# Two-layer decoder with linear and latent attention, cross attention, routed experts

A Trainium2 kernel in Tile, and a series of changes to it. Each change is traced through the code, then its result is given.

`l0_attention` walks 32 token tiles in eight groups of four: the generator `front` normalises a group, projects queries, keys and values and prepares `G.rec`, while `scores`, `state` and `weighted` compute causal linear attention for one tile at a time. Operations are first recorded through `planned`, and `Plan.issue` then emits them from one list in which an op follows everything in its `before`. Rings of SBUF and PSUM tiles give each tag a fixed number of slots, two for `wk`, `pp` and `pm` here, and the plan places a tile's first write after the last use of the tile that many places back. Later phases run cross attention, routed experts and a second attention layer in the same way, and then a quantised feed-forward in `l1_ffn`, which opens no `planned` block of its own. Accesses to the same tile are ordered by dependency tracking, and the residual stream stays in the resident tiles `E.xs`.

## The inputs

The reference program's inputs, by name, type and shape:

~~~text
x: float32 [16, 256, 256]
ctx_1024: float32 [16, 77, 256]
mask_Bx1xSxS2_ff0: float32 [16, 1, 256, 77]
mask_SxS2_ik0: int32 [256, 77]
L0_attn_Wq: float32 [256, 256]
L0_attn_Wk: float32 [256, 256]
L0_attn_Wv: float32 [256, 256]
L0_attn_Wo: float32 [256, 256]
L0_attn_bo: float32 [256]
L0_xattn_wq: float32 [256, 16, 16]
L0_xattn_wk: float32 [256, 16, 16]
L0_xattn_wv: float32 [256, 16, 16]
L0_xattn_wo: float32 [16, 16, 256]
L0_ffn_gate_w: float32 [16, 256]
L0_ffn_w1: float32 [16, 256, 512]
L0_ffn_w2: float32 [16, 512, 256]
L1_attn_Wq: float32 [512, 256]
L1_attn_Wkv_down: float32 [64, 256]
L1_attn_Wk_up: float32 [512, 64]
L1_attn_Wv_up: float32 [512, 64]
L1_attn_Wo: float32 [256, 512]
L1_xattn_Wq: float32 [256, 256]
L1_xattn_bq: float32 [256]
L1_xattn_Wk: float32 [256, 256]
L1_xattn_bk: float32 [256]
L1_xattn_Wv: float32 [256, 256]
L1_xattn_bv: float32 [256]
L1_xattn_Wo: float32 [256, 256]
L1_xattn_bo: float32 [256]
L1_ffn_w_gate: float32 [768, 256]
L1_ffn_w_up: float32 [768, 256]
L1_ffn_w_down: float32 [256, 768]
~~~

## The kernel

This version passes the check below. Parts that the changes do not touch are left out, as marked.

~~~python
from contextlib import ExitStack, contextmanager
from types import SimpleNamespace
import concourse.bass as bass
import concourse.tile as tile
from concourse import bass_isa, mybir
from concourse._compat import with_exitstack
from concourse.masks import make_identity
F32 = mybir.dt.float32
I32 = mybir.dt.int32
U32 = mybir.dt.uint32
AF = mybir.ActivationFunctionType
ALU = mybir.AluOpType
AX = mybir.AxisListType
PSUM = bass.MemoryType.PSUM
DRAM = bass.MemoryType.DRAM
P = 128
B, S, D = 16, 256, 256
S2 = 77
NT = B * S // P
NG = NT // 4
KD = D // P
H0 = 16
# ... lines 23 to 25 left out
NE = 16
DFF = 512
CAP = int(1.25 * B * S * 2 / NE)
NROW = NE * CAP
CT = CAP // P
NR = NROW // P
IFF = 768
MI = IFF // P
MAGIC = 12582912.0
QMAX = 32767.0
class Plan:
    COPY = ("vector", "scalar")
    CHANGE = {
# ... lines 39 to 42 left out
    def __init__(self, tc, near=150):
# ... lines 44 to 46 left out
        for name in ("tensor", "vector", "scalar", "gpsimd", "sync"):
            setattr(self, name, Engine(self, name))
    def ring(self, pool, bufs):
        return Ring(self, pool, bufs)
    @contextmanager
# ... lines 52 to 56 left out
    @contextmanager
    def urgent(self, by):
        self.shift += by
        yield
        self.shift -= by
    @contextmanager
    def after(self, ns):
        old, self.start = self.start, ns
        yield
        self.start = old
# ... lines 67 to 103 left out
    def issue(self):
        self.link()
        ops, after = self.ops, {}
        for op in ops:
            op.left = len(op.before)
            op.ready = op.start
            for b in op.before:
                after.setdefault(b, []).append(op)
        free = {e: 0.0 for e in ("tensor", "vector", "scalar", "gpsimd", "sync")}
        last = "all"
        waiting = {op.index: op for op in ops if not op.left}
        order = []
        while waiting:
            best = {}
            for op in waiting.values():
# ... lines 119 to 121 left out
                start = max(start, op.ready)
                for n, call in enumerate(op.calls if op.choice else op.calls[:1]):
                    begin = max(start, free[call.engine])
                    if call.engine == "tensor":
# ... lines 126 to 151 left out
            for t in op.tiles:
# ... lines 153 to 155 left out
                tile.end = max(tile.end, op.end)
            for nxt in after.get(index, ()):
                nxt.left -= 1
                same = engine == "tensor" == nxt.calls[0].engine
# ... lines 160 to 164 left out
        self.span = max(op.end for op in order)
        with self.tc.manual_schedule():
            for op in order:
                for call in op.calls:
# ... lines 169 to 192 left out
class Ring:
    def __init__(self, plan, pool, bufs):
        self.plan, self.pool, self.bufs, self.made = plan, pool, bufs, {}
    def tile(self, shape, dtype, *, name, tag=None, bufs=None):
        kw = {"bufs": bufs} if bufs else {}
        tag = tag or name
        ap = self.pool.tile(shape, dtype, name=name, tag=tag, **kw)
        made = self.made.setdefault(tag, [])
        n = bufs or self.bufs
        record = SimpleNamespace(name=ap.tensor.name, started=False, users=0, end=0.0)
        record.prior = made[-1] if made else None
        record.older = made[-n] if len(made) >= n else None
        made.append(record)
        self.plan.tiles[ap.tensor.name] = record
        return ap
class Homes:
    def __init__(self, pool):
        self.pool, self.n = pool, 0
    def tile(self, shape, dtype, *, name, tag=None):
        self.n += 1
        return self.pool.tile(shape, dtype, name=f"{name}_{self.n}")
class Engine:
    def __init__(self, plan, name):
        self.plan, self.name = plan, name
# ... lines 217 to 300 left out
def make_env(ctx, tc, ins, out):
    nc = tc.nc
    E = SimpleNamespace(tc=tc, nc=nc, ins=ins, out=out, flip=0)
    const = ctx.enter_context(tc.tile_pool(name="const", bufs=1))
    E.const = const
    E.ident = const.tile([P, P], F32, name="ident")
    make_identity(nc, E.ident)
    E.neghalf = const.tile([P, 4], F32, name="neghalf")
    nc.gpsimd.memset(E.neghalf, -0.5)
    E.eps = const.tile([P, 4], F32, name="eps")
    nc.gpsimd.memset(E.eps, 1e-5)
    rpool = ctx.enter_context(tc.tile_pool(name="resident", bufs=1))
    E.xs = [rpool.tile([P, D], F32, name=f"x{i}", tag=f"x{i}") for i in range(NT)]
    return E
def load_x(E, tiles):
    xin = E.ins["x"].rearrange("b (t p) d -> (b t) p d", p=P)
    for i in tiles:
        E.nc.sync.dma_start(E.xs[i], xin[i])
def load_weight(E, pool, name, rows=P):
    src = E.ins[name]
    k, m = src.shape
    t = pool.tile([rows, k // rows, m], F32, name="w_" + name, tag="w_" + name)
    E.nc.sync.dma_start(t, src.rearrange("(k p) m -> p k m", p=rows))
    return t
def load_row(E, pool, name, rows=P):
    src = E.ins[name]
    t = pool.tile([rows, src.shape[0]], F32, name="r_" + name, tag="r_" + name)
# ... lines 328 to 338 left out
def layernorm(E, pool, tiles, outs):
    nc = E.nc
    n = len(tiles)
    mv = pool.tile([P, 4, 2], F32, name="ln_mv", tag="ln_mv")
    for a, i in enumerate(tiles):
        st = pool.tile([P, 6], F32, name="ln_st", tag="ln_st")
        nc.vector.bn_stats(st, E.xs[i])
        nc.vector.bn_aggr(mv[:, a, :], st)
    rstd = pool.tile([P, 4], F32, name="ln_rstd", tag="ln_rstd")
    nc.gpsimd.tensor_tensor(rstd[:, :n], mv[:, :n, 1], E.eps[:, :n], ALU.add)
    nc.gpsimd.tensor_tensor(rstd[:, :n], rstd[:, :n], E.neghalf[:, :n], ALU.pow)
    for a, i in enumerate(tiles):
        nc.vector.tensor_scalar(
            outs[a], E.xs[i], mv[:, a, 0:1], rstd[:, a : a + 1], ALU.subtract, ALU.mult
        )
def layernorm_act(E, pool, tiles, outs):
    nc = E.nc
    n = len(tiles)
    mv = pool.tile([P, 4, 2], F32, name="la_mv", tag="la_mv")
    for a, i in enumerate(tiles):
        st = pool.tile([P, 6], F32, name="la_st", tag="la_st")
        nc.vector.bn_stats(st, E.xs[i])
        nc.vector.bn_aggr(mv[:, a, :], st)
    rstd = pool.tile([P, 4], F32, name="la_rstd", tag="la_rstd")
    nc.gpsimd.tensor_tensor(rstd[:, :n], mv[:, :n, 1], E.eps[:, :n], ALU.add)
    nc.gpsimd.tensor_tensor(rstd[:, :n], rstd[:, :n], E.neghalf[:, :n], ALU.pow)
    shift = pool.tile([P, 4], F32, name="la_shift", tag="la_shift")
    nc.vector.scalar_tensor_tensor(
        shift[:, :n], mv[:, :n, 0], -1.0, rstd[:, :n], ALU.mult, ALU.mult
    )
    for a, i in enumerate(tiles):
        nc.scalar.activation(
            outs[a], E.xs[i], AF.Identity, bias=shift[:, a : a + 1], scale=rstd[:, a : a + 1]
        )
def transpose_group(E, psum, hs, hT):
    nc = E.nc
    for k in range(KD):
        ps = psum.tile([P, 512], F32, name="ps_ht", tag="pp")
        for a in range(4):
            nc.tensor.transpose(ps[:, a * P : (a + 1) * P], hs[a][:, k * P : (k + 1) * P], E.ident)
        evac(E, hT[:, k, :], ps)
def matmul_k(E, ps, lhs, rhs):
    last = len(lhs) - 1
    for n, (a, b) in enumerate(zip(lhs, rhs, strict=True)):
        E.nc.tensor.matmul(ps, a, b, start=n == 0, stop=n == last)
def project_T(E, psum, w, m, hT, rows=P):
    ps = psum.tile([P, 512], F32, name="ps_pr", tag="pp")
# ... lines 386 to 392 left out
def head_halves(E, pool):
    nc = E.nc
    ones = pool.tile([P, 4], F32, name="hh_ones")
    nc.gpsimd.memset(ones, 1.0)
    sel = pool.tile([P, 4], F32, name="hh_sel")
    nc.gpsimd.affine_select(sel, ones, [[-32, 4]], ALU.is_ge, 0.0, base=0, channel_multiplier=1)
    nc.gpsimd.affine_select(sel, sel, [[32, 4]], ALU.is_ge, 0.0, base=15, channel_multiplier=-1)
    even = pool.tile([P, 1], F32, name="hh_even")
    nc.vector.tensor_reduce(even, sel, AX.X, ALU.add)
    odd = pool.tile([P, 1], F32, name="hh_odd")
    nc.vector.tensor_scalar(odd, even, -1.0, 1.0, ALU.mult, ALU.add)
    return even, odd
def l0_attention(E, W, X, own):
    tc = E.tc
    with ExitStack() as ctx, planned(E) as nc:
        c1 = ctx.enter_context(tc.tile_pool(name="la_c", bufs=1))
        wk = nc.ring(ctx.enter_context(tc.tile_pool(name="la_w", bufs=2)), 2)
        w3 = nc.ring(ctx.enter_context(tc.tile_pool(name="la_w3", bufs=3)), 3)
        pp = nc.ring(ctx.enter_context(tc.tile_pool(name="la_pp", bufs=2, space=PSUM)), 2)
        psc = nc.ring(ctx.enter_context(tc.tile_pool(name="la_sc", bufs=2, space=PSUM)), 2)
        pm = nc.ring(ctx.enter_context(tc.tile_pool(name="la_pm", bufs=2, space=PSUM)), 2)
        with nc.after(4000):
            ones = c1.tile([P, S], F32, name="la_ones")
            nc.gpsimd.memset(ones, 1.0)
            tri = c1.tile([P, P], F32, name="la_tri")
# ... lines 418 to 420 left out
            diag = c1.tile([P, 8, DH0], F32, name="la_diag")
# ... lines 422 to 429 left out
            vz = [[c1.tile([P, 8, 4, DH0], F32, name=f"la_v{r}{a}") for a in range(4)] for r in range(2)]
        for n, ring in enumerate(vz):
            with nc.after(6000 + 14000 * n):
                for t in ring:
                    nc.vector.memset(t, 0.0)
        def phi(out, ps):
            n = out.shape[1]
            e = w3.tile([P, 512], F32, name="phi_e", tag="phi_e", bufs=2)
            nc.scalar.activation(e[:, :n], ps, AF.Relu, scale=-1.0)
            nc.scalar.activation(e[:, :n], e[:, :n], AF.Exp, scale=-1.0)
            nc.vector.scalar_tensor_tensor(out, ps, 0.0, e[:, :n], ALU.max, ALU.add)
        def front(g):
            G = SimpleNamespace(qT=[], qz=[], kT=[], va=vz[g % 2])
            ready[g] = G
            hs = [wk.tile([P, D], F32, name=f"h{a}", tag=f"h{a}") for a in range(4)]
            layernorm_act(E, wk, [4 * g + a for a in range(4)], hs)
            with nc.urgent(-100):
                for a in range(4):
                    x = E.xs[4 * g + a]
                    nc.gpsimd.tensor_tensor(x, x, W.bo0, ALU.add)
            yield
            hT = wk.tile([P, KD, 512], F32, name="hT", tag="hT")
            transpose_group(E, pp, hs, hT)
            yield
            for m in range(KD):
                t = wk.tile([P, 512], F32, name=f"la_k{m}", tag=f"la_k{m}")
# ... lines 456 to 458 left out
            for m in range(KD):
                t = wk.tile([P, 512], F32, name=f"la_q{m}", tag=f"la_q{m}")
                phi(t, project_T(E, pp, W.q0, m, hT))
                G.qT.append(t)
                z = wk.tile([P, 2, 512], F32, name=f"la_z{m}", tag=f"la_z{m}")
# ... lines 464 to 466 left out
                if m == 0:
                    G.rec = wk.tile([P, KD, 512], F32, name="la_rec", tag="la_rec")
                z = G.rec[:, m, :]
                for s in range(2):
                    c = slice(s * S, (s + 1) * S)
# ... lines 472 to 476 left out
            for a in range(4):
                cols = slice(a * P, (a + 1) * P)
                ps = pp.tile([P, 512], F32, name="ps_v", tag="pp")
# ... lines 480 to 487 left out
                if a >= 4 - KD:
                    z = G.rec[:, a - 4 + KD, :]
                    ps = pp.tile([P, 512], F32, name="ps_den", tag="pp")
# ... lines 491 to 496 left out
        def scores(i):
            G, cols = ready[i // 4], slice(i % 4 * P, (i % 4 + 1) * P)
            sc = [psc.tile([P, 2, 512], F32, name="ps_sc", tag="sc") for _ in range(2)]
            with nc.together():
                for m in range(KD):
                    for j in range(4):
                        rows = slice(32 * j, 32 * j + 32)
                        nc.tensor.matmul(
                            sc[j // 2][:, j % 2, m * 2 * P : (m + 1) * 2 * P], G.kT[m][rows, cols],
                            G.qz[m][rows, :, cols], start=True, stop=True,
                        )
            at = []
            for jp in range(2):
                t = w3.tile([P, 2, 4, P], F32, name="la_at", tag="la_at", bufs=4)
                nc.vector.tensor_tensor(
                    t, sc[jp].rearrange("p j (n q) -> p j n q", n=4),
                    tri.unsqueeze(1).unsqueeze(1).to_broadcast([P, 2, 4, P]), ALU.mult,
                )
                at.append(t)
            return at
        def state(i):
            G, cols = ready[i // 4], slice(i % 4 * P, (i % 4 + 1) * P)
            ps = pm.tile([P, 512], F32, name="ps_st", tag="pm")
            for m in range(KD):
                nc.tensor.transpose(ps[:, m * P : (m + 1) * P], G.kT[m][:, cols], E.ident)
            kn = w3.tile([P, D], F32, name="la_kn", tag="la_kn", bufs=2)
# ... lines 523 to 529 left out
            t = w3.tile([P, KD, P], F32, name="la_s", tag="la_s", bufs=2)
# ... lines 531 to 537 left out
        def weighted(i, at):
            G, a = ready[i // 4], i % 4
            cols = slice(a * P, (a + 1) * P)
            second = a % 2 == 1
            pr = pm.tile([P, 512], F32, name="ps_av", tag="pm")
            yield
            if second:
                for m in range(KD):
                    nc.tensor.matmul(
                        pr[:, m * P : (m + 1) * P], G.state[:, m, :], G.qT[m][:, cols],
                        start=m == 0, stop=False, skip_group_check=True,
                    )
            with nc.together():
                for m in range(KD):
                    for par in range(2):
                        for j in range(4):
                            nc.tensor.matmul(
                                pr[32 * j : 32 * j + 32, m * P : (m + 1) * P],
                                G.va[a][:, 4 * m + j, 2 * par : 2 * par + 2, :].rearrange(
                                    "p r e -> p (r e)"
                                ),
                                at[j // 2][:, j % 2, 2 * m + par, :],
                                start=m + par == 0 and not second, stop=par == 1,
                                skip_group_check=True,
                            )
            aT = w3.tile([P, D], F32, name="la_aT", tag="la_aT", bufs=2)
            nc.vector.tensor_tensor(
                aT.rearrange("p (m q) -> p m q", m=KD),
                pr[:, :D].rearrange("p (m q) -> p m q", m=KD), G.rec[:, :, cols], ALU.mult,
            )
            yield
            matmul_k(
                E, pr[:, D:], [aT[:, m * P : (m + 1) * P] for m in range(KD)],
                [W.o0[:, m, :] for m in range(KD)],
            )
            nc.vector.tensor_tensor(E.xs[i], E.xs[i], pr[:, D:], ALU.add)
            yield
        ready = {}
# ... lines 576 to 584 left out
        def ahead():
            cross_consts(E, W, X, own)
            yield
            for g in range(2):
                yield from cross_keys(E, W, X, g, own, pp)
                yield from cross_queries(E, W, X, g, wk, own, pp)
        for i in range(NT):
# ... lines 592 to 594 left out
            if i == NT - 4:
                f = ahead()
            if i + 1 < NT:
                held = scores(i + 1)
                if a % 2:
# ... lines 600 to 606 left out
            if a == 3:
                step(f)
                if i + 5 < NT:
                    f = front(i // 4 + 2)
                    step(f)
            step(st)
        step(f, 20)
def l0_router(E, W, r1, wk, w3, psum):
    tc, nc = E.tc, E.nc
    R = SimpleNamespace()
    R.xd = W.dram.tile([NROW, D], F32, name="moe_x")
    R.yd = W.dram.tile([NROW + 1, D], F32, name="moe_y")
    R.slot = W.route.tile([P, NT, 2], I32, name="slot")
    R.wgt = W.route.tile([P, NT, 2], F32, name="wgt")
    R.writes = []
    zero = r1.tile([P, D], F32, name="rt_zero")
# ... lines 623 to 629 left out
    ones = r1.tile([P, P], F32, name="rt_ones")
    nc.gpsimd.memset(ones, 1.0)
    before = r1.tile([P, P], F32, name="rt_before")
    nc.gpsimd.affine_select(before, ones, [[1, P]], ALU.is_gt, 0.0, base=0, channel_multiplier=-1)
    count_i = r1.tile([P, NE], I32, name="rt_ci")
    nc.gpsimd.iota(count_i, [[1, NE]], base=0, channel_multiplier=0)
    count = r1.tile([P, NE], F32, name="rt_count")
    nc.vector.tensor_copy(count, count_i)
    hits_before = w3.tile([P, 5, NE], F32, name="rt_cum", tag="rt_cum")
# ... lines 639 to 645 left out
    def take(i0, n=4, later=300):
        some = range(n)
        hs = [wk.tile([P, D], F32, name=f"rh{a}", tag=f"rh{a}") for a in some]
        layernorm_act(E, wk, [i0 + a for a in some], hs)
        yield
        hT = wk.tile([P, KD, 512], F32, name="rhT", tag="rhT", bufs=1)
        for k in range(KD):
            ps = psum.tile([P, 512], F32, name="ps_rt", tag="pp")
# ... lines 654 to 659 left out
        pl = psum.tile([P, 4, NE], F32, name="ps_logit", tag="pp")
# ... lines 661 to 665 left out
        prob = w3.tile([P, 4, NE], F32, name="rt_prob", tag="rt_prob")
# ... lines 667 to 671 left out
        top = w3.tile([P, 4, 8], F32, name="rt_top", tag="rt_top")
        sel = w3.tile([P, 4, 8], U32, name="rt_sel", tag="rt_sel")
# ... lines 674 to 676 left out
        expert = w3.tile([P, 2, 4, 1], F32, name="rt_expert", tag="rt_expert")
# ... lines 678 to 681 left out
        hot = w3.tile([P, 2, 4, NE], F32, name="rt_hot", tag="rt_hot")
# ... lines 683 to 687 left out
        hits = w3.tile([P, 4, NE], F32, name="rt_hits", tag="rt_hits")
        hits = hits[:, :n]
        nc.vector.tensor_tensor(hits, hot[:, 0], hot[:, 1], ALU.add)
        cum = w3.tile([P, 5, NE], F32, name="rt_cum", tag="rt_cum")
# ... lines 692 to 696 left out
        pr = psum.tile([P, 4, NE], F32, name="ps_rank", tag="pp")
# ... lines 698 to 708 left out
        rank = w3.tile([P, 2, 4, 1], F32, name="rt_rank", tag="rt_rank")[:, :, :n]
        nc.vector.tensor_reduce(rank, hot, AX.X, ALU.add)
        valid = w3.tile([P, 2, 4, 1], F32, name="rt_valid", tag="rt_valid")[:, :, :n]
        nc.vector.tensor_scalar(valid, rank, float(CAP), None, ALU.is_lt)
        s = w3.tile([P, 2, 4, 1], F32, name="rt_slot", tag="rt_slot")[:, :, :n]
# ... lines 714 to 720 left out
        for a in some:
            if a == 2:
                yield
            for k in range(2):
                with nc.urgent(-later):
                    nc.gpsimd.indirect_dma_start(
                        out=R.xd[:, :],
# ... lines 728 to 732 left out
        both = w3.tile([P, 4, 1], F32, name="rt_both", tag="rt_both")
# ... lines 734 to 742 left out
def cross_consts(E, W, X, pool):
    nc = E.nc
    quarter = pool.tile([P, 2, 4], F32, name="lx_quarter")
# ... lines 746 to 752 left out
    X.sel = pool.tile([P, 4], F32, name="lx_sel")
    nc.vector.tensor_tensor(X.sel, quarter[:, 0, :], quarter[:, 1, :], ALU.add)
    X.vz = [pool.tile([S2, 16, 4, DH0], F32, name=f"lx_v{n}") for n in range(2)]
    for t in X.vz:
        nc.gpsimd.memset(t, 0.0)
def cross_keys(E, W, X, g, own, pp):
# ... lines 759 to 761 left out
    for m in range(KD):
        ps = pp.tile([P, 512], F32, name="ps_k", tag="pp")
# ... lines 764 to 768 left out
        t = own.tile([P, 2, 4, S2], F32, name=f"lx_k{m}", tag=f"lx_k{m}")
# ... lines 770 to 779 left out
    ps = pp.tile([P, 2, D], F32, name="ps_v", tag="pp")
# ... lines 781 to 786 left out
    nc.copy(
        X.vz[g % 3][:, :, ::3, :],
        ps[:S2].rearrange("p b (r h e) -> p (b r) h e", h=2, e=DH0),
    )
    yield
def cross_queries(E, W, X, g, wk, own, pp):
    nc = E.nc
    masks = E.ins["mask_Bx1xSxS2_ff0"].rearrange("b o (t p) k -> p (b o t) k", p=P)
    G = SimpleNamespace(qT=[])
    X.ready[g] = G
    G.bias = own.tile([P, 4, S2], F32, name="lx_bias", tag="lx_bias")
    nc.sync.dma_start(G.bias, masks[:, 4 * g : 4 * g + 4, :])
    hs = [wk.tile([P, D], F32, name=f"h{a}", tag=f"h{a}") for a in range(4)]
    layernorm(E, wk, [4 * g + a for a in range(4)], hs)
    yield
    hT = wk.tile([P, KD, 512], F32, name="hT", tag="hT")
    for k in range(KD):
        ps = pp.tile([P, 512], F32, name="ps_ht", tag="pp")
# ... lines 805 to 810 left out
    for m in range(KD):
        ps = project_T(E, pp, W.xq0, m, hT)
        t = own.tile([P, 512], F32, name=f"lx_q{m}", tag=f"lx_q{m}")
# ... lines 814 to 816 left out
def l0_cross(E, W, X, raw, made):
    tc = E.tc
    Q = 4
    with ExitStack() as ctx, planned(E) as nc:
        c1 = ctx.enter_context(tc.tile_pool(name="lx_c", bufs=1))
        wk = nc.ring(ctx.enter_context(tc.tile_pool(name="lx_w", bufs=2)), 2)
        w3 = nc.ring(ctx.enter_context(tc.tile_pool(name="lx_w3", bufs=3)), 3)
        pp = nc.ring(ctx.enter_context(tc.tile_pool(name="lx_pp", bufs=3, space=PSUM)), 3)
        psc = nc.ring(ctx.enter_context(tc.tile_pool(name="lx_sc", bufs=2, space=PSUM)), 2)
        pm = nc.ring(ctx.enter_context(tc.tile_pool(name="lx_pm", bufs=1, space=PSUM)), 1)
        third = c1.tile([S2, 16, 4, DH0], F32, name="lx_v2")
        nc.gpsimd.memset(third, 0.0)
        X.vz.append(third)
        R = l0_router(E, W, c1, wk, w3, pp)
        def scores(i):
            G, a = X.ready[i // 4], i % 4
            cols = slice(a * P, (a + 1) * P)
            sums = w3.tile([P, KD, 8], F32, name="lx_sum", tag="lx_sum")
            filled = []
            for m in range(KD):
                sc = psc.tile([P, 2, 512], F32, name="ps_sc", tag="sc")
                with nc.together():
                    for r in range(2):
                        rows = slice(64 * r, 64 * r + 64)
                        nc.tensor.matmul(
                            sc[:, r, : Q * S2], G.qT[m][rows, cols],
                            X.keyed[i // 4][m][rows, i % 4 // 2, :, :].rearrange("p n k -> p (n k)"),
                            start=True, stop=True,
                        )
                filled.append(sc)
            weights = []
            for m in range(KD):
                s = w3.tile([P, 8, S2], F32, name="lx_s", tag="lx_s", bufs=4)
                nc.vector.tensor_tensor(
                    s.rearrange("p (r n) k -> p r n k", r=2),
                    filled[m][:, :, : Q * S2].rearrange("p r (n k) -> p r n k", n=Q),
                    G.bias[:, a, :].unsqueeze(1).unsqueeze(1).to_broadcast([P, 2, Q, S2]),
                    ALU.add,
                )
                mx = w3.tile([P, 8, 1], F32, name="lx_mx", tag="lx_mx")
                nc.vector.tensor_reduce(mx, s, AX.X, ALU.max)
                nc.gpsimd.tensor_tensor(s, s, mx.to_broadcast([P, 8, S2]), ALU.subtract)
                nc.scalar.activation(s, s, AF.Exp)
                nc.vector.tensor_reduce(sums[:, m, :], s, AX.X, ALU.add)
                weights.append(s)
            rec = w3.tile([P, H0], F32, name="lx_rec", tag="lx_rec")
            nc.vector.reciprocal(rec, sums.rearrange("p m n -> p (m n)"))
            wide = w3.tile([P, H0, DH0], F32, name="lx_wide", tag="lx_wide")
            nc.gpsimd.tensor_copy(wide, rec.unsqueeze(2).to_broadcast([P, H0, DH0]))
            return weights, wide
        def weighted(i, held):
            weights, wide = held
            vb = X.vz[i // 4 % 3]
            r0 = 8 * (i % 4 // 2)
            sT = {}
            for m in range(KD):
                for par in range(2):
                    pt = pp.tile([P, 512], F32, name="ps_pt", tag="pp")
                    for j in range(4):
                        nc.tensor.transpose(
                            pt[:S2, j * P : (j + 1) * P], weights[m][:, 2 * j + par, :], E.ident
                        )
                    t = w3.tile([S2, 4, P], F32, name="lx_sT", tag="lx_sT", bufs=4)
                    nc.copy(t.rearrange("p n q -> p (n q)"), pt[:S2])
                    sT[m, par] = t
                yield
            pr = pm.tile([P, 512], F32, name="ps_rec", tag="pm")
            for m in range(KD):
                nc.tensor.transpose(
                    pr[:, D + m * P : D + (m + 1) * P],
                    wide[:, 8 * m : 8 * m + 8, :].rearrange("p h e -> p (h e)"), E.ident,
                )
            with nc.together():
                for m in range(KD):
                    for par in range(2):
                        for j in range(4):
                            nc.tensor.matmul(
                                pr[32 * j : 32 * j + 32, m * P : (m + 1) * P],
                                vb[:, r0 + 4 * m + j, 2 * par : 2 * par + 2, :].rearrange(
                                    "p r e -> p (r e)"
                                ),
                                sT[m, par][:, j, :], start=par == 0, stop=par == 1,
                                skip_group_check=True,
                            )
            rT = w3.tile([P, D], F32, name="lx_rT", tag="lx_rT", bufs=2)
            nc.copy(rT, pr[:, D:])
            aT = w3.tile([P, D], F32, name="lx_aT", tag="lx_aT", bufs=2)
            nc.vector.tensor_tensor(aT, pr[:, :D], rT, ALU.mult)
            yield
            matmul_k(
                E, pr[:, D:], [aT[:, m * P : (m + 1) * P] for m in range(KD)],
                [W.xo0[:, m, :] for m in range(KD)],
            )
            nc.vector.tensor_tensor(E.xs[i], E.xs[i], pr[:, D:], ALU.add)
            yield
        none = iter(())
# ... lines 913 to 916 left out
        f = kv = route = last = none
        for i in range(NT):
            g, a = divmod(i, 4)
            mine = weighted(i, held)
# ... lines 921 to 949 left out
        V = SimpleNamespace()
# ... lines 951 to 954 left out
def cross_weights(E, R, pool, tp, psum):
    nc = E.nc
    SC = (D // 16) ** -0.5
    bq, bk, bv = R.vec
    wqT, wkT, wvT = R.wqT, R.wkT, R.wvT
    on = pool.tile([P, 2, S2], F32, name="cx_on")
    nc.vector.tensor_scalar(on, R.mask, 0.0, None, ALU.not_equal)
    drop = pool.tile([P, 2, S2], F32, name="cx_drop")
    nc.vector.tensor_scalar(drop, on, -1.0, 1e9, ALU.add, ALU.mult)
    wqk = pool.tile([P, KD, D], F32, name="cx_wqk")
    wvo = pool.tile([P, KD, D], F32, name="cx_wvo")
    for t, lhs, rhs, scale in ((wqk, wkT, wqT, SC), (wvo, wvT, R.xo, 1.0)):
        ps = psum.tile([P, KD, D], F32, name="ps_ww", tag="pp")
# ... lines 968 to 973 left out
    rows_q = tp.tile([P, KD, P], F32, name="cx_bqr")
    rows_v = tp.tile([P, KD, S2], F32, name="cx_bvr")
    nc.vector.tensor_scalar(rows_q, bq.unsqueeze(2).to_broadcast([P, KD, P]), SC, None, ALU.mult)
    nc.vector.tensor_copy(rows_v, bv.unsqueeze(2).to_broadcast([P, KD, S2]))
    ps = psum.tile([P, 8], F32, name="ps_b", tag="pp")
# ... lines 979 to 992 left out
    wb = pool.tile([P, KD, P], F32, name="cx_wb")
    nc.vector.tensor_copy(wb, ps[:, 0:2].unsqueeze(2).to_broadcast([P, KD, P]))
    shift = pool.tile([P, 5], F32, name="cx_shift")
    nc.vector.tensor_scalar(shift[:, 2:4], ps[:, 2:4], SC, None, ALU.mult)
    nc.vector.tensor_copy(shift[:, 4:5], ps[:, 4:5])
    ps = psum.tile([P, D], F32, name="ps_bv", tag="pp")
# ... lines 999 to 1001 left out
    vb = pool.tile([S2, D], F32, name="cx_vb")
    nc.vector.tensor_tensor(vb, ps[:S2], R.bo, ALU.add)
    return SimpleNamespace(on=on, drop=drop, wqk=wqk, wvo=wvo, wb=wb, shift=shift, vb=vb)
def l0_gather(E, pool, routed, i):
# ... lines 1006 to 1008 left out
    for k in range(2):
        yg = pool.tile([P, D], F32, name="ex_yg", tag="ex_yg")
# ... lines 1011 to 1022 left out
def l1_tokens(E, W, F, V, routed):
    tc = E.tc
    GK = 4 * S2
    MH = H1 * DH1 // P
    aq, wvo, down = V.latent
    X = V.cross
    with ExitStack() as ctx, planned(E) as nc:
        wk = nc.ring(ctx.enter_context(tc.tile_pool(name="l1_w", bufs=2)), 2)
        w3 = nc.ring(ctx.enter_context(tc.tile_pool(name="l1_w3", bufs=3)), 3)
        pp = nc.ring(ctx.enter_context(tc.tile_pool(name="l1_pp", bufs=4, space=PSUM)), 4)
        psc = nc.ring(ctx.enter_context(tc.tile_pool(name="l1_sc", bufs=2, space=PSUM)), 2)
        back = nc.ring(ctx.enter_context(tc.tile_pool(name="l1_back", bufs=6)), 6)
        def normed(g, some=range(4)):
            hs = [wk.tile([P, D], F32, name=f"h{a}", tag=f"h{a}") for a in range(len(some))]
            layernorm(E, wk, [4 * g + a for a in some], hs)
            return hs
        def turned(hs, hT):
            n = len(hs) * P
            for k in range(KD):
                ps = pp.tile([P, 512], F32, name="ps_ht", tag="pp")
# ... lines 1043 to 1047 left out
        def front(g):
# ... lines 1049 to 1052 left out
            hT = wk.tile([P, KD, 512], F32, name="hT", tag="hT")
# ... lines 1054 to 1056 left out
            F1.latT = wk.tile([P, 512], F32, name="sa_latT", tag="sa_latT")
            nc.copy(F1.latT, ps)
            yield
            for m in range(MH):
                ps = project_T(E, pp, aq, m, hT)
                t = wk.tile([P, 512], F32, name=f"sa_q{m}", tag=f"sa_q{m}")
                nc.copy(t, ps)
                F1.qT.append(t)
                if m == 0:
                    ps = pp.tile([P, 4, DH1], F32, name="ps_lat", tag="pp")
# ... lines 1067 to 1071 left out
                    F1.lat = wk.tile([P, 4, DH1], F32, name="sa_lat", tag="sa_lat")
                    nc.copy(F1.lat, ps)
                yield
        def front_by_sequence(g):
            F1 = SimpleNamespace(qT=[])
            ready[g] = F1
            hT = wk.tile([P, KD, 512], F32, name="hT", tag="hT")
            F1.latT = wk.tile([P, 512], F32, name="sa_latT", tag="sa_latT")
            F1.lat = wk.tile([P, 4, DH1], F32, name="sa_lat", tag="sa_lat")
            for m in range(MH):
                F1.qT.append(wk.tile([P, 512], F32, name=f"sa_q{m}", tag=f"sa_q{m}"))
            for b in range(2):
# ... lines 1084 to 1088 left out
                hs = [wk.tile([P, D], F32, name=f"h{a}", tag=f"h{a}") for a in range(2)]
                layernorm(E, wk, tiles, hs)
                for k in range(KD):
                    ps = pp.tile([P, 512], F32, name="ps_ht", tag="pp")
# ... lines 1093 to 1097 left out
                for w, m, t in [(down, 0, F1.latT)] + [(aq, m, F1.qT[m]) for m in range(MH)]:
                    ps = pp.tile([P, 512], F32, name="ps_pr", tag="pp")
# ... lines 1100 to 1104 left out
                ps = pp.tile([P, 4, DH1], F32, name="ps_lat", tag="pp")
# ... lines 1106 to 1110 left out
        def scores(i):
            F1 = ready[i // 4]
            a = i % 4
            cols = slice(a * P, (a + 1) * P)
            first = a - a % 2
            keys = slice(first * P, first * P + S)
            top = w3.tile([P, H1], F32, name="sa_top", tag="sa_top")
            sums = w3.tile([P, H1], F32, name="sa_sum", tag="sa_sum")
            weights = []
            for mp in range(2):
                sc = psc.tile([P, 2, 2, S], F32, name="ps_sc", tag="sc")
                with nc.together():
                    for mm in range(2):
                        for r in range(2):
                            rows = slice(64 * r, 64 * r + 64)
                            nc.tensor.matmul(
                                sc[:, r, mm, :], F1.qT[2 * mp + mm][rows, cols],
                                F1.latT[rows, keys], start=True, stop=True,
                            )
                nc.vector.tensor_reduce(
                    top[:, 4 * mp : 4 * mp + 4].rearrange("p (mm r) -> p r mm", r=2),
                    sc, AX.X, ALU.max, negate=True,
                )
                e = w3.tile([P, 4, S], F32, name="sa_e", tag="sa_e", bufs=4)
                for n in range(4):
                    h = 4 * mp + n
                    nc.scalar.activation(
                        e[:, n, :], sc[:, n % 2, n // 2, :], AF.Exp,
                        bias=top[:, h : h + 1], accum_out=sums[:, h : h + 1],
                    )
                rec = w3.tile([P, 4], F32, name="sa_rec", tag="sa_rec")
                nc.vector.reciprocal(rec, sums[:, 4 * mp : 4 * mp + 4])
                nc.gpsimd.tensor_tensor(
                    e, e, rec.unsqueeze(2).to_broadcast([P, 4, S]), ALU.mult
                )
                weights.append(e)
            return weights
        def weighted(i, weights):
            lat = ready[i // 4].lat
            first = i % 4 - i % 2
            eT = {}
            for kc in range(2):
                for par in range(2):
                    pt = pp.tile([P, MH, P], F32, name="ps_pt", tag="pp")
                    for m in range(MH):
                        nc.tensor.transpose(
                            pt[:, m, :],
                            weights[m // 2][:, 2 * (m % 2) + par, kc * P : (kc + 1) * P], E.ident,
                        )
                    t = w3.tile([P, MH, P], F32, name="sa_eT", tag="sa_eT", bufs=4)
                    nc.copy(t, pt)
                    eT[kc, par] = t
            yield
            av = pp.tile([P, MH, P], F32, name="ps_av", tag="pp")
            with nc.together():
                for kc in range(2):
                    for par in range(2):
                        nc.tensor.matmul(
                            av[DH1 * par : DH1 * par + DH1], lat[:, first + kc, :], eT[kc, par],
                            start=kc == 0, stop=kc == 1,
                        )
            aT = w3.tile([P, MH, P], F32, name="sa_aT", tag="sa_aT", bufs=2)
            nc.copy(aT, av)
            yield
            po = pp.tile([P, 512], F32, name="ps_po", tag="pp")
            matmul_k(
                E, po[:, :D], [aT[:, m, :] for m in range(MH)], [wvo[:, m, :] for m in range(MH)]
            )
            nc.vector.tensor_tensor(E.xs[i], E.xs[i], po[:, :D], ALU.add)
            yield
        keys = SimpleNamespace()
        def keys_of(b0):
            cols = slice(b0 * S2, b0 * S2 + GK)
            keys.mapped = []
            for m in range(KD):
                ps = pp.tile([P, 512], F32, name="ps_k", tag="pp")
# ... lines 1187 to 1190 left out
                t = wk.tile([P, GK], F32, name=f"cx_k{m}", tag=f"cx_k{m}")
                nc.scalar.activation(t, ps[:, :GK], AF.Identity, bias=X.shift[:, 2 + m : 3 + m])
                keys.mapped.append(t)
            ps = pp.tile([P, 512], F32, name="ps_kb", tag="pp")
# ... lines 1195 to 1198 left out
            t = wk.tile([P, 4, S2], F32, name="cx_kb", tag="cx_kb")
# ... lines 1200 to 1203 left out
        def values(g):
# ... lines 1205 to 1208 left out
            C = SimpleNamespace(kT=[t[:, b0 * S2 : (b0 + 2) * S2] for t in keys.mapped])
            crossed[g] = C
            ps = pp.tile([P, 2, D], F32, name="ps_v", tag="pp")
# ... lines 1212 to 1217 left out
            C.v = wk.tile([S2, 2, D], F32, name="cx_v", tag="cx_v")
# ... lines 1219 to 1221 left out
            bias = wk.tile([P, 2, 2, S2], F32, name="cx_bias", tag="cx_bias")
# ... lines 1223 to 1231 left out
        def weights_of(hT, kT, bias, some):
            n = len(some)
            ps = pp.tile([P, 4, S2], F32, name="ps_cs", tag="pp")
# ... lines 1235 to 1239 left out
            s = w3.tile([P, 4, S2], F32, name="cx_s", tag="cx_s", bufs=2)[:, :n]
# ... lines 1241 to 1247 left out
            top = w3.tile([P, 4], F32, name="cx_top", tag="cx_top")
            nc.vector.tensor_reduce(top[:, :n], s, AX.X, ALU.max, negate=True)
            sums = w3.tile([P, 4], F32, name="cx_sum", tag="cx_sum")
# ... lines 1251 to 1256 left out
        def cross(g, some=range(4)):
# ... lines 1258 to 1260 left out
            C = crossed[g]
            hT = wk.tile([P, KD, 512], F32, name="hT", tag="hT")
# ... lines 1263 to 1265 left out
            rec = w3.tile([P, 4], F32, name="cx_rec", tag="cx_rec")
            nc.vector.reciprocal(rec[:, :n], sums[:, :n])
            yield
            pt = pp.tile([P, 512], F32, name="ps_ct", tag="pp")
            for j in range(n):
                nc.tensor.transpose(pt[:S2, j * P : (j + 1) * P], s[:, j, :], E.ident)
            eT = w3.tile([S2, 4, P], F32, name="cx_eT", tag="cx_eT", bufs=2)[:, :n]
            nc.copy(eT.rearrange("p a q -> p (a q)"), pt[:S2, : n * P])
            yield
            for h in range(n // 2):
                av = pp.tile([P, 2, D], F32, name="ps_cv", tag="pp")
# ... lines 1277 to 1371 left out
def l0_experts(E, W, routed, between):
    tc = E.tc
    with ExitStack() as ctx, planned(E) as nc:
        wm = nc.ring(ctx.enter_context(tc.tile_pool(name="ex_m", bufs=2)), 2)
        wk = nc.ring(ctx.enter_context(tc.tile_pool(name="ex_w", bufs=2)), 2)
        pt = nc.ring(ctx.enter_context(tc.tile_pool(name="ex_pt", bufs=3, space=PSUM)), 3)
        ph = nc.ring(ctx.enter_context(tc.tile_pool(name="ex_ph", bufs=2, space=PSUM)), 2)
        pw = nc.ring(ctx.enter_context(tc.tile_pool(name="ex_pw", bufs=1, space=PSUM)), 1)
        def behind_scatters(read):
            for w in routed.writes:
                tc.add_manual_dep(
# ... lines 1383 to 1388 left out
        HC = CAP // 2
        for e in range(NE):
            w1 = wm.tile([P, KD, DFF], F32, name="w1", tag="w1")
            nc.sync.dma_start(w1, E.ins["L0_ffn_w1"][e].rearrange("(k p) f -> p k f", p=P))
            w2 = wm.tile([P, DFF // P, D], F32, name="w2", tag="w2")
            nc.sync.dma_start(w2, E.ins["L0_ffn_w2"][e].rearrange("(k p) f -> p k f", p=P))
            xg = wk.tile([P, CT, D], F32, name="ex_xg", tag="ex_xg")
# ... lines 1396 to 1400 left out
            xT = wk.tile([P, KD, CAP], F32, name="ex_xT", tag="ex_xT")
            for c in range(CT):
                ps = pt.tile([P, KD, P], F32, name="ps_xT", tag="pt")
# ... lines 1404 to 1406 left out
            h = wk.tile([P, DFF // P, CAP], F32, name="ex_h", tag="ex_h")
            for f in range(DFF // P):
                ps = ph.tile([P, 2, 512], F32, name="ps_h", tag="ph")
# ... lines 1410 to 1417 left out
            y = wk.tile([P, CT, D], F32, name="ex_y", tag="ex_y")
            for c in range(CT):
                ps = pt.tile([P, D], F32, name="ps_y", tag="pt")
# ... lines 1421 to 1430 left out
def load_weights_1(E, pool):
    nc = E.nc
    R = SimpleNamespace()
# ... lines 1434 to 1436 left out
    for n in ("L1_attn_Wk_up", "L1_attn_Wv_up"):
        t = pool.tile([P, H1 // 2, P], F32, name="w_" + n)
# ... lines 1439 to 1450 left out
    with nc.allow_non_contiguous_dma(reason="three vectors of 256"):
        for n in ("bq", "bk", "bv"):
            t = pool.tile([P, KD], F32, name="cx_" + n)
# ... lines 1454 to 1456 left out
    R.mask = pool.tile([P, 2, S2], I32, name="cx_mask")
    nc.sync.dma_start(R.mask, E.ins["mask_SxS2_ik0"].rearrange("(t p) k -> p t k", p=P))
    return R
def latent_weights(E, R, pool, tp, psum):
    nc = E.nc
    MH = H1 * DH1 // P
    wkk, wvv = R.pair
    aq = pool.tile([P, KD, MH * P], F32, name="sa_aq")
    for k in range(KD):
        ps = psum.tile([P, MH, P], F32, name="ps_wt", tag="pp")
# ... lines 1467 to 1473 left out
    wvo = pool.tile([P, MH, D], F32, name="sa_wvo")
    for m0 in range(0, MH, 2):
        ps = psum.tile([P, 2, D], F32, name="ps_wt", tag="pp")
# ... lines 1477 to 1481 left out
    twice = pool.tile([P, KD, 2, DH1], F32, name="sa_down")
    nc.gpsimd.tensor_copy(twice, R.down.unsqueeze(2).to_broadcast([P, KD, 2, DH1]))
    return aq, wvo, twice.rearrange("p k r c -> p k (r c)")
def ffn_weights(E, ctx, tctx):
    tc = E.tc
    rpool = ctx.enter_context(tc.tile_pool(name="ffn_weights", bufs=1, side="right"))
    pool = tctx.enter_context(tc.tile_pool(name="fw_w", bufs=2))
    E.ffn = {
        n: rpool.tile([P, k, m], F32, name="ffn_" + n)
# ... lines 1491 to 1493 left out
    def make(name, psum, tag):
# ... lines 1495 to 1500 left out
        w = wk.tile([P, o // P, n], F32, name="fw_w", tag="fw_w")
        nc.sync.dma_start(w, src.rearrange("(m p) n -> p m n", p=P))
        blocks = w.rearrange("p m (b c) -> p (m b) c", c=32)
        s = wk.tile([P, nb, 1], F32, name="fw_s", tag="fw_s")
        nc.vector.tensor_reduce(s, blocks, AX.X, ALU.max, apply_absolute_value=True)
        nc.vector.tensor_scalar(s, s, 1.0 / 7.0, 1e-12, ALU.mult, ALU.max)
        r = wk.tile([P, nb, 1], F32, name="fw_r", tag="fw_r")
# ... lines 1508 to 1511 left out
        for k in range(n // P):
            for m0 in range(0, o // P, 3):
                mn = min(3, o // P - m0)
                ps = psum.tile([P, 512], F32, name="ps_wT", tag=tag)
# ... lines 1516 to 1522 left out
def peak(E, out, in_, axis=AX.X):
    E.nc.vector.tensor_reduce(out, in_, axis, ALU.max, apply_absolute_value=True)
def ffn_input(E, ctx):
    nc = E.nc
    c1 = ctx.enter_context(E.tc.tile_pool(name="ff_x", bufs=1, side="right"))
    F = SimpleNamespace()
    F.xT = [c1.tile([P, KD, 512], F32, name=f"ff_x{g}") for g in range(NG)]
    F.peaks = c1.tile([P, NG + 1], F32, name="ff_px")
    F.magic = c1.tile([P, 1], F32, name="ff_magic")
    nc.gpsimd.memset(F.magic, MAGIC)
    def take(g, pool, psum, some=range(4)):
        hs = [pool.tile([P, D], F32, name=f"fh{a}", tag=f"h{a}") for a in range(len(some))]
# ... lines 1535 to 1537 left out
        for k in range(KD):
            ps = psum.tile([P, 512], F32, name="ps_ht", tag="pp")
# ... lines 1540 to 1549 left out
def l1_ffn(E, F):
    tc, nc = E.tc, E.nc
    I16, U16 = mybir.dt.int16, mybir.dt.uint16
    MC = 2
    NP = MI // MC
    with ExitStack() as ctx:
        c1 = ctx.enter_context(tc.tile_pool(name="ff_c", bufs=1))
        big = ctx.enter_context(tc.tile_pool(name="ff_g", bufs=1))
        wk = ctx.enter_context(tc.tile_pool(name="ff_w", bufs=3))
        pu = ctx.enter_context(tc.tile_pool(name="ff_pu", bufs=4, space=PSUM))
        dram = ctx.enter_context(tc.tile_pool(name="ff_dram", bufs=1, space=DRAM))
        up, gate, down = (E.ffn[n] for n in ("up", "gate", "down"))
        def scales(peaks, name, unit=None):
            m = c1.tile([P, 1], F32, name="ff_m" + name)
            nc.vector.tensor_reduce(m, peaks, AX.X, ALU.max)
            s = c1.tile([P, 1], F32, name="ff_s" + name)
# ... lines 1566 to 1569 left out
            inv = c1.tile([P, 1], F32, name="ff_i" + name)
# ... lines 1571 to 1574 left out
        def rounded(out, in_, inv):
            nc.scalar.activation(out, in_, AF.Identity, bias=F.magic[:, 0:1], scale=inv[:, 0:1])
        def low16(t, dtype):
            return t.bitcast(dtype)[:, :, ::2]
        G = [big.tile([P, MI, 512], F32, name=f"ff_g{n}") for n in range(NG)]
        def branch(w, n, c, name):
            ps = pu.tile([P, MC, 512], F32, name="ps_" + name, tag="pu")
# ... lines 1582 to 1591 left out
        stat = {x: c1.tile([P, len(pieces)], F32, name="ff_p" + x) for x in ("u", "g", "s", "o")}
# ... lines 1593 to 1604 left out
        sg16 = c1.tile([P, 1], F32, name="ff_sg16")
        nc.vector.tensor_scalar(sg16, sg, 1.0 / 65536.0, None, ALU.mult)
        kept = {}
        for at, (n, c) in enumerate(pieces):
            ps = branch(up, n, c, "up")
            peak(E, stat["u"][:, at : at + 1], ps, AX.XY)
            if at % 4 == 3:
                t = wk.tile([P, MC, 512], F32, name="ff_c", tag="ff_c", bufs=1)
                nc.scalar.copy(t, ps)
                kept[at] = dram.tile([P, MC, 512], F32, name=f"ff_u{at}")
                nc.sync.dma_start(kept[at], t)
            gp = piece(n, c)
            gq = wk.tile([P, MC, 512], F32, name="ff_a", tag="ff_a")
            rounded(gq, gp, ig)
            sig = wk.tile([P, MC, 512], F32, name="ff_b", tag="ff_b")
# ... lines 1620 to 1627 left out
        unit = c1.tile([P, 1], F32, name="ff_unit")
        nc.vector.tensor_tensor(unit, su, ss, ALU.mult)
        for at, (n, c) in enumerate(pieces):
            gp = piece(n, c)
            uq = wk.tile([P, MC, 512], F32, name="ff_a", tag="ff_a")
            if at in kept:
                u = wk.tile([P, MC, 512], F32, name="ff_c", tag="ff_c", bufs=1)
# ... lines 1635 to 1638 left out
            gq = wk.tile([P, MC, 512], F32, name="ff_b", tag="ff_b")
# ... lines 1640 to 1644 left out
        for n in range(NG):
            for a in range(4):
# ... lines 1647 to 1650 left out
                ps = pu.tile([P, MC, 512], F32, name="ps_out", tag="pu")[:, 0, :D]
# ... lines 1652 to 1656 left out
def load_weights(E, outer, inner, first):
    tc = E.tc
    l1 = outer.enter_context(tc.tile_pool(name="shared", bufs=1))
    W = SimpleNamespace()
    W.dram = outer.enter_context(tc.tile_pool(name="moe_dram", bufs=1, space=DRAM))
    W.route = outer.enter_context(tc.tile_pool(name="moe_route", bufs=1))
    l0 = inner.enter_context(tc.tile_pool(name="weights_0", bufs=1))
    W.own = Homes(inner.enter_context(tc.tile_pool(name="lx_first", bufs=1)))
    la = first.enter_context(tc.tile_pool(name="weights_la", bufs=1))
# ... lines 1666 to 1680 left out
def tile_decoder(ctx: ExitStack, tc: tile.TileContext, ins: dict, out: bass.AP):
    E = make_env(ctx, tc, ins, out)
    with ExitStack() as outer:
        made = outer.enter_context(tc.tile_pool(name="weights_1", bufs=1))
        with ExitStack() as inner:
            X = SimpleNamespace(ready={}, keyed={})
            with ExitStack() as first:
                W = load_weights(E, outer, inner, first)
                l0_attention(E, W, X, W.own)
            raw = load_weights_1(E, inner.enter_context(tc.tile_pool(name="raw_1", bufs=1)))
# ... lines 1691 to 1697 left out
        F = ffn_input(E, ctx)
# ... lines 1699 to 1721 left out
def kernel(**inputs):
# ... lines 1723 to 1726 left out
    aps = {
        n: nc.dram_tensor(f"in_{n}", a.shape, mybir.dt.from_np(a.dtype), kind="ExternalInput").ap()
        for n, a in arrays.items()
    }
    out = nc.dram_tensor("out_x", (B, S, D), F32, kind="ExternalOutput").ap()
# ... lines 1732 to 1736 left out
~~~

## The check

Each version is built for the chip and then run in the instruction-level simulator with its race detector on. The run must end, and the outputs must be finite and agree with the reference within bounds. A version can fail by a data race (a PSUM bank conflict among them), a semaphore race, a deadlock, NaN or inf, wrong values, a read of memory that it has not written, or a refusal by the build. The simulator fills memory that was never written with NaN and refuses most reads of bytes that still belong to an earlier tile. Tile gives a tile its slot at its first write; tiles of one tag take their slots in the order in which the code first writes them, while other ready work may be reordered; a deadlock over slots is found when the kernel is built.

## Change 1, to the kernel above

~~~diff
--- before.py
+++ after.py
@@ -428,10 +428,9 @@
             )
             halves = head_halves(E, c1)
             vz = [[c1.tile([P, 8, 4, DH0], F32, name=f"la_v{r}{a}") for a in range(4)] for r in range(2)]
-        for n, ring in enumerate(vz):
-            with nc.after(6000 + 14000 * n):
+            for ring in vz:
                 for t in ring:
-                    nc.vector.memset(t, 0.0)
+                    nc.gpsimd.memset(t, 0.0)
         def phi(out, ps):
             n = out.shape[1]
             e = w3.tile([P, 512], F32, name="phi_e", tag="phi_e", bufs=2)
~~~

The zero fills of the eight `vz` tiles move from the vector engine, with a separate start time per ring, to gpsimd inside the `nc.after(4000)` block. Two things are to be checked: whether each `vz` memset stays ordered before the strided copy into `G.va[a]` and the matmuls reading it, and whether gpsimd's new issue order still lets the `la_rstd` slots be written and released without a cycle.

All eight `vz` tiles come from `c1`, and their memsets are recorded before `front` is even defined. The copy in `front` writes `G.va[a][:, :, ::3, :]`, indices 0 and 3 of the axis of four. The matmul in `weighted` reads `2 * par : 2 * par + 2`, so indices 1 and 2 must hold the zeros. Copy and matmul touch the memset's own tile, and `issue` keeps an op out of `waiting` until `op.left` is zero. The fill stays first on either engine, and GpSimd can write these SBUF tiles.

A memset has no input, and each `c1` name has its own slot, so besides its turn on gpsimd only the start of 4000 holds it. `la_rstd` has two slots; group g + 2 needs the readers of group g's finished tile, one `scalar_tensor_tensor` on vector and four activations on scalar. None of them reads a `vz` tile. Every queue is cut from the single list `order`, where an op follows its `before`, so a memset can delay a `la_rstd` write but cannot close a circle with it.

Verdict: it passes the check.

Result: the version passed the check.

## Change 2, to the kernel above

~~~diff
--- before.py
+++ after.py
@@ -485,8 +485,8 @@
                     G.va[a][:, :, ::3, :],
                     ps[:, :D].rearrange("p (r h e) -> p r h e", r=8, h=2),
                 )
-                if a >= 4 - KD:
-                    z = G.rec[:, a - 4 + KD, :]
+                if a < KD:
+                    z = G.rec[:, a, :]
                     ps = pp.tile([P, 512], F32, name="ps_den", tag="pp")
                     nc.tensor.matmul(
                         ps, diag.rearrange("p h e -> p (h e)"), z, start=True, stop=True
~~~

In `front`, the `ps_den` work on `G.rec` moves from the last two passes of the loop over `a` to its first two. Two things are to be checked: whether both halves of `G.rec[:, a, :]` are fully written before the `ps_den` matmul reads them, and whether `ps_v` and `ps_den` take and free the two `pp` slots in an order that can always proceed.

`z = G.rec[:, m, :]` is taken inside `for m in range(KD)`, and `c = slice(s * S, (s + 1) * S)` with `s` of 0 and 1 spans columns 0 to 511. Both values of `m` are done in the record before `for a in range(4)` starts. KD is 2, so passes 0 and 1 select `G.rec[:, 0, :]` and `G.rec[:, 1, :]`, the two slices that `a - 4 + KD` selected in passes 2 and 3. The `ps_den` matmul reads a tile whose writes are recorded earlier, and the read-after-write dependency holds it behind both halves.

The six `pp` tiles of the loop are now first written as `ps_v`, `ps_den`, `ps_v`, `ps_den`, `ps_v`, `ps_v`, each placed by the plan after the last use of the tile two places back. A `ps_v` slot is freed by the copy into `G.va[a]`, which needs no `ps_den` of its own group. The name `ps` is rebound for the next tile, so a `ps_den` is read within its own pass. Each slot wait points back to work recorded earlier, and two slots suffice.

Verdict: it passes the check.

Result: the version passed the check.

## Change 3, on top of change 1

~~~diff
--- before.py
+++ after.py
@@ -484,8 +484,8 @@
                     G.va[a][:, :, ::3, :],
                     ps[:, :D].rearrange("p (r h e) -> p r h e", r=8, h=2),
                 )
-                if a >= 4 - KD:
-                    z = G.rec[:, a - 4 + KD, :]
+                if a < KD:
+                    z = G.rec[:, a, :]
                     ps = pp.tile([P, 512], F32, name="ps_den", tag="pp")
                     nc.tensor.matmul(
                         ps, diag.rearrange("p h e -> p (h e)"), z, start=True, stop=True
~~~

With the `vz` fills on gpsimd, the `ps_den` matmul and what follows it on `G.rec` now run for `a` of 0 and 1 instead of 2 and 3. Two things are to be checked: whether the new order of `ps_v` and `ps_den` first writes keeps the two `pp` slots free of a cycle, and whether every slice of `G.rec` is final before `weighted` multiplies by it.

With KD of 2, the loop over `a` first writes `ps_v`, `ps_den`, `ps_v`, `ps_den`, `ps_v`, `ps_v`. In the plan the second `ps_v` waits for the first one, whose slot is freed by the copy into `G.va[0]`; the second `ps_den` waits for the first one; the last two `ps_v` follow the same way. A copy needs its matmul, a zeroed tile and, from group 2 on, the earlier `weighted` and `state` matmuls that read the same `vz` tile; the gpsimd memset has no input and no shared slot. A `ps_den` is read in its own pass, because `ps` is rebound afterwards. No release waits on a `pp` tile recorded later, so the two slots always turn over.

`weighted` multiplies by `G.rec[:, :, cols]`, which spans both values of `m`. Slice 0 gets its `ps_den` in pass 0 and slice 1 in pass 1; passes 2 and 3 leave `G.rec` alone. In the version it starts from these passes were 2 and 3 of the same generator, so the last write moves only earlier in the record. The multiply is a read after those writes on one tile, and it waits for them.

Verdict: it passes the check.

Result: the version passed the check.

## Change 4, on top of change 3

~~~diff
--- before.py
+++ after.py
@@ -442,10 +442,9 @@
             ready[g] = G
             hs = [wk.tile([P, D], F32, name=f"h{a}", tag=f"h{a}") for a in range(4)]
             layernorm_act(E, wk, [4 * g + a for a in range(4)], hs)
-            with nc.urgent(-100):
-                for a in range(4):
-                    x = E.xs[4 * g + a]
-                    nc.gpsimd.tensor_tensor(x, x, W.bo0, ALU.add)
+            for a in range(4):
+                x = E.xs[4 * g + a]
+                nc.gpsimd.tensor_tensor(x, x, W.bo0, ALU.add)
             yield
             hT = wk.tile([P, KD, 512], F32, name="hT", tag="hT")
             transpose_group(E, pp, hs, hT)
~~~

The in-place gpsimd adds of `W.bo0` to `E.xs` are now recorded at normal priority, without `nc.urgent(-100)`. Two things are to be checked: whether each add stays behind the `layernorm_act` reads of the same `E.xs` tile and ahead of its residual add in `weighted`, and whether the resulting gpsimd order lets `la_rstd` and the `pp` tiles obtain their slots.

`layernorm_act` is called before the loop of adds, so `nc.vector.bn_stats(st, E.xs[i])` and the scalar activation are recorded as earlier readers of each tile that `nc.gpsimd.tensor_tensor(x, x, W.bo0, ALU.add)` rewrites. `weighted` later records `nc.vector.tensor_tensor(E.xs[i], E.xs[i], pr[:, D:], ALU.add)`, which reads the add's output. `urgent` changes only `self.shift`, while `issue` takes ops from `waiting`, where `op.left` is zero. Priority chooses among permitted ops, so both edges stand.

An add names only `E.xs`, one slot per tag, and `W.bo0`; it takes and frees no ring slot. `la_rstd` is freed by a vector op and four activations, none of which reads an add's output. The Trainium skill's page "PSUM — Partial Sum Buffer" states that GpSimd cannot touch PSUM, so no `pp` tile is read by an add's engine. A `pp` reader can wait for gpsimd work such as a `la_rstd` write or a `vz` memset. All queues are cut from one `order`, so an add can delay those but never waits for something queued behind itself.

Verdict: it passes the check.

Result: the version passed the check.

## Change 5, on top of change 1

~~~diff
--- before.py
+++ after.py
@@ -442,10 +442,9 @@
             ready[g] = G
             hs = [wk.tile([P, D], F32, name=f"h{a}", tag=f"h{a}") for a in range(4)]
             layernorm_act(E, wk, [4 * g + a for a in range(4)], hs)
-            with nc.urgent(-100):
-                for a in range(4):
-                    x = E.xs[4 * g + a]
-                    nc.gpsimd.tensor_tensor(x, x, W.bo0, ALU.add)
+            for a in range(4):
+                x = E.xs[4 * g + a]
+                nc.gpsimd.tensor_tensor(x, x, W.bo0, ALU.add)
             yield
             hT = wk.tile([P, KD, 512], F32, name="hT", tag="hT")
             transpose_group(E, pp, hs, hT)
~~~

The `nc.urgent(-100)` around the four `W.bo0` adds in `front` is removed, so they are scheduled at default priority among gpsimd's other work. Two things are to be checked: whether the gpsimd issue order, `vz` memsets included, leaves no cycle over the `la_rstd` and `h` slots, and whether `bn_stats` and the activation in `layernorm_act` read each `E.xs` tile before its add overwrites it.

The adds use `E.xs` and `W.bo0`, neither of which lives in a ring, and the `vz` memsets write `c1` tiles without any input. `la_rstd` and each `h{a}` have two slots. Group g + 2 takes `la_rstd` after group g's `scalar_tensor_tensor` and four activations, and takes `h{a}` after group g's transposes in `transpose_group`. No reader among these uses an add's output; the first to use it is the residual add in `weighted`, which frees a `pm` tile. An add itself waits for the activation that reads its `E.xs` tile, so that group's two `la_rstd` writes stand ahead of it on gpsimd. Every queue follows the one list `order`, where each op comes after its `before`, and no circle closes.

In `layernorm_act` both `nc.vector.bn_stats(st, E.xs[i])` and the activation reading `E.xs[i]` are recorded ahead of the loop of adds. The in-place add is a write after those reads on the same tile. `urgent` moves `self.shift` alone and leaves `op.before` intact, so the add enters `waiting` only after both reads have been placed.

Verdict: it passes the check.

Result: the version passed the check.
